# A change to a kernel

A Trainium2 kernel in raw Bass. Each change is traced through the code before it is run; then its result is given, and at the end why.

## The inputs

The reference program's inputs, by name, type and shape:

~~~text
x: float32 [8, 256, 512]
ctx_512: float32 [8, 256, 128]
L0_attn_W_qkv: float32 [512, 4096]
L0_attn_W_z: float32 [512, 2048]
L0_attn_W_b: float32 [512, 16]
L0_attn_W_a: float32 [512, 16]
L0_attn_conv_w: float32 [4096, 4]
L0_attn_dt_bias: float32 [16]
L0_attn_A_log: float32 [16]
L0_attn_norm_weight: float32 [128]
L0_attn_W_out: float32 [2048, 512]
L0_xattn_Wc: float32 [512, 512]
L0_xattn_bc: float32 [512]
L0_ffn_w_gate: float32 [2048, 512]
L0_ffn_w_up: float32 [2048, 512]
L0_ffn_w_down: float32 [512, 2048]
~~~

## The kernel

This version passes the check below. Parts that the changes do not touch are left out, as marked.

~~~python
from contextlib import ExitStack
import concourse.bass as bass
from concourse import mybir
F32 = mybir.dt.float32
F32R = mybir.dt.float32r
F16 = mybir.dt.float16
BF16 = mybir.dt.bfloat16
F8 = mybir.dt.float8e4
I32 = mybir.dt.int32
ALU = mybir.AluOpType
ACT = mybir.ActivationFunctionType
AX_X = mybir.AxisListType.X
P = 128
B, T, D = 8, 256, 512
KT = D // P
TT = B * T // P
HK, HV, DK = 8, 16, 128
PAIRS = B // 2
STEPS = HK * PAIRS
# ... lines 20 to 25 stand in the diff
def bcast(ap, dim, n):
    u = ap.unsqueeze(dim)
    shape = list(u.shape)
    shape[dim] = n
    return u.to_broadcast(shape)
def clear_semaphores(nc, first, last):
# ... lines 32 to 37 left out
def prepare(nc, ctx, ident, neg_half, x, W_b, W_a, conv_w, dt_bias, A_log, norm_weight):
    sh = Shared()
    def keep(name, shape, dt):
        return ctx.enter_context(nc.sbuf_tensor(name, shape, dt))
    sh.ident, sh.neg_half = ident, neg_half
    sh.ident16 = keep("ident16", [P, P], F16)
    sh.ones = keep("ones", [P, P], F32)
    sh.mask_ge = keep("mask_ge", [P, P], F32)
    sh.mask_gt = keep("mask_gt", [P, P], F32)
# ... lines 47 to 53 stand in the diff
    sh.norm_half = keep("norm_half", [P, 1], F32)
    sh.gates = keep("gates", [P, 2 * (STEPS + 1), 16], F32)
    with ExitStack() as st:
        def sb(name, shape, dt):
            return st.enter_context(nc.sbuf_tensor(name, shape, dt))
        def ps(name, shape, dt):
            return st.enter_context(nc.psum_tensor(name, shape, dt))
        def sem(name):
            return st.enter_context(nc.semaphore(name))
# ... lines 63 to 75 left out
        blocks = sb("blocks", [P, LEVELS + 2, P], F16)
# ... lines 77 to 94 left out
        x_in, small_in = [sem(f"x_in{k}") for k in range(2)], sem("small_in")
        const, consts_done = sem("const"), sem("consts_done")
        stat, ln_var, rstd_done, xn_done = sem("stat"), sem("ln_var"), sem("rstd_done"), sem("xn_done")
        transposed, xt_done, hi_done, lo_done = sem("transposed"), sem("xt_done"), sem("hi_done"), sem("lo_done")
        ba_ps, ba_done, ba_turned = sem("ba_ps"), sem("ba_done"), sem("ba_turned")
        gate_act, gate_dve, cum_ps = sem("gate_act"), sem("gate_dve"), sem("cum_ps")
        R = TT // 2
        BEFORE = 2
        with nc.Block() as block:
# ... lines 104 to 121 left out
            def _(pool):
# ... lines 123 to 127 left out
                def low_part(i, odd):
                    for k in range(2):
                        pool.wait_ge(hi_done, 2 * i + k + 1)
                        tok = bass.ds((2 * i + k) * P, P)
                        pool.tensor_tensor(sh.xn_lo[:, :, tok], xn_t[:, odd, k, :].rearrange("p (k t) -> p k t", k=KT),
                                           sh.xn_hi[:, :, tok].bitcast(F32), ALU.subtract).then_inc(lo_done, 1)
                pool.memset(sh.ones[:, :], 1.0).then_inc(const, 1)
                pool.memset(sh.neg_half[:, :], -0.5).then_inc(const, 1)
                pool.wait_ge(const, 2)
                pool.affine_select(out=sh.mask_ge[:, :], in_=sh.ones[:, :], compare_op=ALU.is_ge, fill=0.0, base=0,
                                   pattern=[[1, P]], channel_multiplier=-1).then_inc(const, 1)
                pool.wait_ge(const, 3)
                pool.affine_select(out=sh.ident[:, :], in_=sh.mask_ge[:, :], compare_op=ALU.is_ge, fill=0.0, base=0,
                                   pattern=[[-1, P]], channel_multiplier=1).then_inc(consts_done, 1)
                pool.sem_inc(lo_done, BEFORE)
# ... lines 143 to 150 left out
                pool.affine_select(out=sh.mask_gt[:, :], in_=sh.ones[:, :], compare_op=ALU.is_gt, fill=0.0, base=0,
                                   pattern=[[1, P]], channel_multiplier=-1).then_inc(const, 1)
                pool.affine_select(out=sh.mask_lt[:, :], in_=sh.ones[:, :], compare_op=ALU.is_gt, fill=0.0, base=0,
                                   pattern=[[-1, P]], channel_multiplier=1).then_inc(consts_done, 1)
                pool.memset(blocks[:, :, :], 1.0).then_inc(const, 1)
                pool.wait_ge(const, 5)
                for l in range(LEVELS + 1):
                    m = 2 ** l
                    v = blocks[:, l, :].rearrange("p (c w) -> p c w", w=m)
                    pool.affine_select(out=v, in_=v, compare_op=ALU.is_ge, fill=0.0, base=0,
                                       pattern=[[-m, P // m], [0, m]], channel_multiplier=1).then_inc(const, 1)
                pool.wait_ge(const, 5 + LEVELS + 1)
                for l in range(LEVELS + 1):
                    m = 2 ** l
                    v = blocks[:, l, :].rearrange("p (c w) -> p c w", w=m)
                    pool.affine_select(out=v, in_=v, compare_op=ALU.is_ge, fill=0.0, base=m - 1,
# ... lines 167 to 176 stand in the diff
                    for k in range(2):
                        dve.wait_ge(x_in[k], 16 * (i + 1))
                        dve.bn_stats(stats[:, k, :], x_sb[:, bass.ds(2 * i + k, 1), :].rearrange("p a d -> p (a d)"))
                    dve.drain()
                    for k in range(2):
                        dve.bn_aggr(moments[:, odd, k, :], stats[:, k, :]).then_inc(stat, 1)
                    for k in range(2):
# ... lines 184 to 186 left out
                        dve.tensor_scalar(var_eps[:, odd, k:k + 1], moments[:, odd, k, 1:2], LN_EPS, None,
                                          ALU.add).then_inc(ln_var, 1)
                def normalise(i, odd):
                    for k in range(2):
# ... lines 191 to 193 left out
                        dve.tensor_scalar(xn[:, k, :], x_sb[:, bass.ds(2 * i + k, 1), :].rearrange("p a d -> p (a d)"),
                                          moments[:, odd, k, 0:1], rstd[:, odd, k:k + 1],
                                          ALU.subtract, ALU.mult).then_inc(xn_done, 1)
# ... lines 197 to 220 left out
                dve.tensor_tensor(y[:, :, :], ps_ba[:, :, HV:], bcast(bias_row[:, :], 1, TT), ALU.add).then_inc(gate_dve, 1)
                dve.wait_ge(gate_act, 3)
                dve.tensor_scalar(beta[:, :, :], beta[:, :, :], 0.5, 0.5, ALU.mult, ALU.add).then_inc(gate_dve, 1)
                dve.tensor_scalar(u[:, :, :], ya[:, :, :], 1.0, None, ALU.add).then_inc(gate_dve, 1)
                dve.wait_ge(gate_dve, 3)
                dve.tensor_scalar(um1[:, :, :], u[:, :, :], -1.0, None, ALU.add).then_inc(gate_dve, 1)
# ... lines 227 to 229 left out
                dve.tensor_tensor(um1[:, :, :], um1[:, :, :], is0[:, :, :], ALU.add).then_inc(gate_dve, 1)
# ... lines 231 to 236 left out
                dve.tensor_tensor(ln_u[:, :, :], ln_u[:, :, :], is0[:, :, :], ALU.add).then_inc(gate_dve, 1)
# ... lines 238 to 240 left out
                dve.scalar_tensor_tensor(out=y[:, :, :], in0=y[:, :, :], scalar=0.0, in1=ln_u[:, :, :],
                                         op0=ALU.max, op1=ALU.add).then_inc(gate_dve, 1)
                dve.wait_ge(gate_dve, 11)
                dve.tensor_tensor(g[:, :, :], y[:, :, :], bcast(e_alog[:, :], 1, TT), ALU.mult).then_inc(gate_dve, 1)
# ... lines 245 to 249 left out
                dve.tensor_tensor(g_lo[:, :, :], g[:, :, :], g_hi[:, :, :].bitcast(F32), ALU.subtract).then_inc(gate_dve, 1)
# ... lines 251 to 260 left out
            def _(pe):
                def transposes(i):
                    for k in range(2):
# ... lines 264 to 266 left out
                        for c in range(KT):
                            last = pe.transpose(ps_t[k][:, c * P:(c + 1) * P], xn[:, k, c * P:(c + 1) * P], sh.ident[:, :])
# ... lines 269 to 276 left out
                pe.sem_inc(ba_ps, BEFORE)
# ... lines 278 to 288 left out
                for t in range(TT):
                    last = pe.transpose(ps_ba[:, t, :], ba_t[:, t, :], sh.ident[0:2 * HV, 0:2 * HV])
# ... lines 291 to 297 left out
            def _(act):
                def copy_turned(i, odd):
                    for k in range(2):
# ... lines 301 to 303 left out
                        act.activation(xn_t[:, odd, k, :], ps_t[k][:, :], ACT.Copy).then_inc(xt_done, 1)
                def copy_gates(i, odd):
                    act.wait_ge(ba_ps, i + 1 + BEFORE)
                    act.activation(ba_t[:, bass.ds(2 * i, 2), :], ps_bat[odd][:, :, :], ACT.Copy).then_inc(ba_done, 1)
                act.sem_inc(ba_done, BEFORE)
# ... lines 309 to 330 left out
def delta_rule(nc, sh, W_qkv, W_z, out_t):
    with ExitStack() as st:
        def sb(name, shape, dt):
            return st.enter_context(nc.sbuf_tensor(name, shape, dt))
        def sem(name):
            return st.enter_context(nc.semaphore(name))
# ... lines 337 to 341 left out
        S = range(2)
# ... lines 343 to 366 left out
        decay = [sb(f"decay{s}", [P, 4, P], F32) for s in S]
        kk_diag = [sb(f"kk_diag{s}", [P, 2, P], F32) for s in S]
        qk_diag = [sb(f"qk_diag{s}", [P, 2, P], F32) for s in S]
        kk_off = [sb(f"kk_off{s}", [P, P], F32) for s in S]
        qk_off = [sb(f"qk_off{s}", [P, P], F32) for s in S]
# ... lines 372 to 382 stand in the diff
        v = [sb(f"v{s}", [P, 4, P], F32) for s in S]
        w = [sb(f"w{s}", [P, 4, P], F32) for s in S]
        o = [sb(f"o{s}", [P, 4, P], F32) for s in S]
        w_decayed, o_off = kk_diag, qk_diag
        o_out = [sb(f"o_out{s}", [P, 2, T], F32) for s in S]
# ... lines 388 to 392 left out
        bank_a = [st.enter_context(nc.psum_tensor(f"bank_a{s}", [P, 4, P], F32)) for s in S]
        bank_b = [st.enter_context(nc.psum_tensor(f"bank_b{s}", [P, 4, P], F32)) for s in S]
        bank_c = [st.enter_context(nc.psum_tensor(f"bank_c{s}", [P, 4, P], F32)) for s in S]
        w_in = [sem(f"w_in{i}") for i in range(RAW)]
        w_hi_done, w_lo_done = sem("w_hi_done"), sem("w_lo_done")
        proj_ps = sem("proj_ps")
        proj_ev = sem("proj_ev")
        conv = sem("conv")
        th_done, silu_done = sem("th_done"), sem("silu_done")
        sq_done, ss_ps, ss_done, rn_done = sem("sq_done"), sem("ss_ps"), sem("ss_done"), sem("rn_done")
        r_split, diag_done, rk_ps, k_done = sem("r_split"), sem("diag_done"), sem("rk_ps"), sem("k_done")
        z_th_done, z_mul, z_done = sem("z_th_done"), sem("z_mul"), sem("z_done")
# ... lines 405 to 413 stand in the diff
        w_ps, w0_done, aw_ps, res_done, w_done = two("w_ps"), two("w0_done"), two("aw_ps"), two("res_done"), two("w_done")
        wd_done, yz_ps, v2_done, vr_done, off_done = (two("wd_done"), two("yz_ps"), two("v2_done"), two("vr_done"),
                                                      two("off_done"))
        o_ps, o0_done, o1_done, oss_done, ovar = two("o_ps"), two("o0_done"), two("o1_done"), two("oss_done"), two("ovar")
        opow, oscale, on_done, ot_ps, out_done, out_dma = (two("opow"), two("oscale"), two("on_done"), two("ot_ps"),
                                                           two("out_done"), two("out_dma"))
        with nc.Block() as zero:
            @zero.sync
            def _(sp):
# ... lines 423 to 425 left out
                for s in S:
                    sp.sem_inc(out_dma[s], 16 * FIRST)
            @zero.tensor
            def _(pe):
                pe.sem_inc(rk_ps, FIRST)
            @zero.scalar
            def _(act):
                for s in S:
                    act.sem_inc(o0_done[s], FIRST)
            @zero.gpsimd
            def _(pool):
                pool.memset(qkv[:, :, :], 0.0)
                pool.memset(z_silu[:, :, :], 0.0)
                pool.memset(k_unit[:, :], 0.0)
# ... lines 440 to 445 stand in the diff
            def _(dve):
                dve.memset(conv_in[:, :, :, :], 0.0)
                for z in (z_raw, z_th):
                    dve.memset(z[:, :, :], 0.0)
                dve.memset(q_scale[:, :, :], 0.0)
                for done in (conv, k_done, *o1_done, *res_done):
                    dve.sem_inc(done, FIRST)
        with nc.Block() as block:
# ... lines 454 to 484 left out
            def _(pe):
                def project(n, g, p, first, last):
                    tok = bass.ds(N2 * p, N2)
                    for part in range(first, last):
                        j, k = part // KT, part % KT
                        if k == 0:
# ... lines 491 to 493 left out
                            elif j < 4:
# ... lines 495 to 497 left out
                        cols = slice(P * j, P * j + P)
# ... lines 499 to 513 left out
                def scores(n):
                    pe.wait_ge(k_done, n + FIRST)
                    blocks = [(slice(T * s, T * s + P), slice(T * s + P, T * s + T), slice(T * s, T * s + T)) for s in S]
                    for s in S:
                        b0, b1, both = blocks[s]
                        pe.wait_ge(o0_done[s], n + FIRST)
                        pe.matmul(bank_a[s][:, 0:2, :], k_unit[:, b0], k_unit[:, both], start=True, stop=True)
                        pe.matmul(bank_a[s][:, 2, :], k_unit[:, b1], k_unit[:, b1], start=True,
                                  stop=True).then_inc(kk_ps[s], 1)
                    for s in S:
                        b0, b1, both = blocks[s]
                        pe.wait_ge(res_done[s], 2 * n + FIRST)
                        pe.matmul(bank_b[s][:, 0:2, :], k_unit[:, b0], qkv[:, 0, both], start=True, stop=True)
                        pe.matmul(bank_b[s][:, 2, :], k_unit[:, b1], qkv[:, 0, b1], start=True,
                                  stop=True).then_inc(qk_ps[s], 1)
                def values(n):
                    for s in S:
                        pe.wait_ge(kk_off_done[s], n + 1)
                        pe.wait_ge(silu_done, 3 * n + 1)
                        for hb in range(4):
                            k, e = hb // 2, hb % 2
                            at = T * s + P * k
                            last = pe.transpose(bank_a[s][:, hb, :], qkv[:, 2 + e, at:at + P], sh.ident[:, :])
                        last.then_inc(v_ps[s], 1)
                def first_inverse(n):
# ... lines 539 to 554 stand in the diff
                        pe.wait_ge(r_done[s], LEVELS * n + l + 1)
                        if l == 0:
# ... lines 557 to 571 stand in the diff
                    else:
                        pe.wait_ge(vr_done[s], n + 1)
                    for e in range(2):
                        last = pe.matmul(bank_c[s][:, e, :], inv_r[s][:, 2 * k + e, :], v_r[s][:, e, :],
                                         start=True, stop=True)
                    last.then_inc(w_ps[s], 1)
                def residual(n, k, s):
# ... lines 579 to 583 left out
                    for e in range(2):
                        last = pe.matmul(bank_b[s][:, e, :], ia_t[s][:, 2 * k + e, :], w[s][:, 2 * k + e, :],
                                         start=True, stop=True)
                    last.then_inc(aw_ps[s], 1)
                def correct(n, k, s):
                    pe.wait_ge(res_done[s], 2 * n + k + 1 + FIRST)
                    for e in range(2):
                        last = pe.matmul(bank_c[s][:, e, :], inv_r[s][:, 2 * k + e, :], resid[s][:, e, :],
                                         start=True, stop=True)
                    last.then_inc(w_ps[s], 1)
                def between(n, s):
                    pe.wait_ge(wd_done[s], n + 1)
                    pe.matmul(bank_b[s][:, 0:2, :], kk_off[s][:, :], w_decayed[s][:, :, :], start=True, stop=True)
                    pe.matmul(bank_b[s][:, 2:4, :], qk_off[s][:, :], w_decayed[s][:, :, :], start=True,
                              stop=True).then_inc(yz_ps[s], 1)
                def outputs(n, k, s):
                    pe.wait_ge(w_done[s], 2 * n + k + 1)
                    bank = bank_c[s] if k else bank_a[s]
                    for e in range(2):
                        last = pe.matmul(bank[:, e, :], attn_t[s][:, 2 * k + e, :], w[s][:, 2 * k + e, :],
# ... lines 604 to 617 left out
                def to_channels(n, projects):
                    for s in S:
# ... lines 620 to 622 left out
                        for e in range(2):
                            for k in range(2):
                                last = pe.transpose(proj[s][:, (2 * e + k) * P:(2 * e + k + 1) * P], o[s][:, 2 * k + e, :],
                                                    sh.ident[:, :])
                        last.then_inc(ot_ps[s], 1)
                def step(n, g, p):
# ... lines 629 to 638 left out
                    for l in range(LEVELS):
# ... lines 640 to 680 left out
            def _(act):
                def tile_copy(n, j):
                    act.wait_ge(proj_ps, TILES * n + j + 1)
                    src = proj[j % 2][:, :]
                    if j < 4:
                        by_batch = src.rearrange("p (b t) -> p b t", b=2)
                        act.wait_ge(conv, CONVS * n + FIRST)
                        act.activation(conv_in[:, j, :, TAPS - 1:], by_batch, ACT.Copy)
                        act.wait_ge(*((qk_ps[1], n + 1) if j < 2 else (v_ps[1], n + 1)))
                        act.activation(qkv[:, j, :].rearrange("p (b t) -> p b t", b=2), by_batch, ACT.Copy,
                                       scale=taps[:, j, TAPS - 1:]).then_inc(proj_ev, 1)
                    else:
                        act.wait_ge(z_done, n + 1 + FIRST)
                        act.activation(z_raw[:, j - 4, :], src, ACT.Copy).then_inc(proj_ev, 1)
                def split(g, j):
                    act.wait_ge(w_in[j % RAW], 16 * (TILES // RAW * g + j // RAW + 1))
                    act.activation(w_hi[:, :, P * j:P * j + P], w_raw[j % RAW][:, :, :], ACT.Copy).then_inc(w_hi_done, 1)
                def squares(n):
                    for s in S:
# ... lines 700 to 706 stand in the diff
                    for s in S:
                        act.wait_ge(d_ps[s], n + 1)
                        act.activation(decay[s][:, :, :], proj[s][:, :].rearrange("p (h t) -> p h t", h=4),
                                       ACT.Exp).then_inc(decay_done[s], 1)
                    squares(n)
# ... lines 712 to 714 left out
                    for s in S:
                        act.wait_ge(kk_done[s], n + 1)
                        act.activation(kk_off[s][:, :], bank_a[s][:, 1, :], ACT.Copy).then_inc(kk_off_done[s], 1)
                    for s in S:
                        act.wait_ge(qk_done[s], n + 1)
                        act.activation(qk_off[s][:, :], bank_b[s][:, 1, :], ACT.Copy).then_inc(qk_off_done[s], 1)
                    if project:
# ... lines 722 to 746 stand in the diff
                            if l == 3:
                                act.wait_ge(conv, CONVS * n + CONVS // 2 + FIRST)
                                act.wait_ge(silu_done, 3 * n + 1)
                                act.activation(th[:, :, :], qkv[:, 0:2, :], ACT.Tanh).then_inc(th_done, 1)
                            if next_g is not None and l in (0, 1, 5):
                                split(next_g, l if l < 2 else 2)
                    def w_copy(k):
                        for s in S:
                            act.wait_ge(w_ps[s], 4 * n + 2 * k + 1)
                            act.activation(w[s][:, 2 * k:2 * k + 2, :], bank_c[s][:, 0:2, :],
                                           ACT.Copy).then_inc(w0_done[s], 1)
                    w_copy(0)
                    if project:
                        act.wait_ge(silu_done, 3 * n + 3)
                        act.activation(th[:, :, :], qkv[:, 0:2, :], ACT.Square).then_inc(sq_done, 1)
# ... lines 762 to 764 left out
                    for s in S:
                        act.wait_ge(v2_done[s], n + 1)
                        act.activation(v_r[s][:, :, :], v[s][:, 2:4, :], ACT.Copy).then_inc(vr_done[s], 1)
                    for s in S:
                        for e in range(2):
                            last = act.activation(o_off[s][:, e, :], bank_b[s][:, 2 + e, :], ACT.Copy,
# ... lines 771 to 777 left out
                    for s in S:
                        act.wait_ge(o_ps[s], 2 * n + 1)
                        act.activation(o[s][:, 0:2, :], bank_a[s][:, 0:2, :], ACT.Copy).then_inc(o0_done[s], 1)
# ... lines 781 to 792 left out
            def _(dve):
                def tap(n, j, k):
# ... lines 795 to 800 left out
                    dve.scalar_tensor_tensor(out=out, in0=conv_in[:, j, :, k:k + T], scalar=taps[:, j, k:k + 1], in1=out,
                                             op0=ALU.mult, op1=ALU.add).then_inc(conv, 1)
                def silu(n, i):
                    tiles, places = (slice(2, 4), slice(0, 2)) if i == 0 else (slice(i - 1, i), slice(i - 1, i))
                    dve.wait_ge(th_done, 2 * n + (1 if i == 0 else 2))
                    dve.scalar_tensor_tensor(out=qkv[:, tiles, :], in0=th[:, places, :], scalar=1.0, in1=qkv[:, tiles, :],
                                             op0=ALU.add, op1=ALU.mult).then_inc(silu_done, 1)
                def split(j, count):
                    dve.wait_ge(w_hi_done, count)
                    cols = slice(P * j, P * j + P)
                    dve.tensor_tensor(w_lo[:, :, cols], w_raw[j % RAW][:, :, :], w_hi[:, :, cols].bitcast(F32),
                                      ALU.subtract).then_inc(w_lo_done, 1)
# ... lines 813 to 817 left out
                def variances(n):
                    for s in S:
                        dve.wait_ge(oss_done[s], n + 1)
                        dve.wait_ge(gate_done, 4 * n + 1)
                        dve.tensor_tensor(o_var[s][:, :].rearrange("p (k e) -> p k e", k=2),
                                          o_ss[s][:, :].rearrange("p (k e) -> p k e", k=2),
                                          bcast(q_last[:, 1, 2 * s:2 * s + 2], 2, 2), ALU.mult).then_inc(ovar[s], 1)
                    for s in S:
                        dve.wait_ge(ovar[s], 2 * n + 1)
                        dve.tensor_scalar(o_var[s][:, :], o_var[s][:, :], 1.0 / DK, EPS, ALU.mult, ALU.add).then_inc(ovar[s], 1)
# ... lines 828 to 846 left out
                def step(n, project, next_g):
                    for s in S:
                        dve.wait_ge(kk_ps[s], n + 1)
                        dve.tensor_tensor(kk_diag[s][:, :, :], bank_a[s][:, 0:3:2, :], bcast(sh.mask_gt[:, :], 1, 2),
                                          ALU.mult).then_inc(kk_done[s], 1)
                        dve.wait_ge(decay_done[s], n + 1)
                        dve.wait_ge(kk_done[s], n + 1)
                        dve.wait_ge(ia_done[s], n + FIRST)
                        for hb in range(4):
                            last = dve.scalar_tensor_tensor(out=a_t[s][:, hb, :], in0=decay[s][:, hb, :],
                                                            scalar=gate[:, s, hb:hb + 1], in1=kk_diag[s][:, hb // 2, :],
# ... lines 858 to 865 stand in the diff
                    variances(n)
                    for s in S:
                        dve.wait_ge(qk_ps[s], n + 1)
                        dve.tensor_tensor(qk_diag[s][:, :, :], bank_b[s][:, 0:3:2, :], bcast(sh.mask_ge[:, :], 1, 2),
                                          ALU.mult).then_inc(qk_done[s], 1)
                    silu(n, 0)
                    def attention(s):
                        dve.wait_ge(qk_done[s], n + 1)
                        for hb in range(4):
                            dve.scalar_tensor_tensor(out=attn_t[s][:, hb, :], in0=decay[s][:, hb, :],
                                                     scalar=gate[:, s, hb:hb + 1], in1=qk_diag[s][:, hb // 2, :],
                                                     op0=ALU.mult, op1=ALU.mult)
                    if project:
                        tap(n, 0, 0)
# ... lines 880 to 887 stand in the diff
                            attention(0)
                        if project:
                            if l in (1, 2):
                                tap(n, 1, l - 1)
                                tap(n, 0, l)
# ... lines 893 to 899 left out
                    def take_residual(k):
                        for s in S:
                            dve.wait_ge(aw_ps[s], 2 * n + k + 1)
                            dve.tensor_tensor(resid[s][:, 0:2, :], v[s][:, 2 * k:2 * k + 2, :], bank_b[s][:, 0:2, :],
                                              ALU.subtract).then_inc(res_done[s], 1)
                    def add_correction(k, s):
                        dve.wait_ge(w_ps[s], 4 * n + 2 * k + 2)
                        wk = w[s][:, 2 * k:2 * k + 2, :]
                        dve.tensor_tensor(wk, wk, bank_c[s][:, 0:2, :], ALU.add).then_inc(w_done[s], 1)
# ... lines 909 to 924 left out
                    if project:
                        dve.wait_ge(ss_ps, n + 1)
                        dve.tensor_scalar(sumsq[:, :], proj[0][:, 0:8], EPS, None, ALU.add).then_inc(ss_done, 1)
                    v_tap(2, 2)
                    for s in S:
                        dve.wait_ge(yz_ps[s], n + 1)
                        for e in range(2):
                            last = dve.scalar_tensor_tensor(out=v[s][:, 2 + e, :], in0=bank_b[s][:, e, :],
                                                            scalar=gate[:, s, 4 + e:5 + e], in1=v[s][:, 2 + e, :],
                                                            op0=ALU.mult, op1=ALU.add)
# ... lines 935 to 949 left out
                    for s in S:
                        dve.wait_ge(o_ps[s], 2 * n + 2)
                        dve.wait_ge(off_done[s], n + 1)
                        dve.tensor_tensor(o[s][:, 2:4, :], bank_c[s][:, 0:2, :], o_off[s][:, :, :],
                                          ALU.subtract).then_inc(o1_done[s], 1)
# ... lines 955 to 974 left out
            def _(pool):
                def normalise(n):
# ... lines 977 to 979 left out
                    for s in S:
                        pool.wait_ge(opow[s], n + 1)
                        pool.tensor_tensor(o_scale[s][:, :].rearrange("p (k e) -> p k e", k=2),
                                           o_pow[s][:, :].rearrange("p (k e) -> p k e", k=2),
                                           bcast(q_last[:, 0, 2 * s:2 * s + 2], 2, 2), ALU.mult).then_inc(oscale[s], 1)
                    for s in S:
                        pool.wait_ge(oscale[s], n + 1)
                        pool.tensor_tensor(o[s][:, :, :], o[s][:, :, :], bcast(o_scale[s][:, :], 2, P),
# ... lines 988 to 994 left out
                def step(n, project):
                    normalise(n)
                    for s in S:
                        pool.wait_ge(a_done[s], n + 1)
                        pool.tensor_tensor(ia_t[s][:, :, :], a_t[s][:, :, :], bcast(sh.ident[:, :], 1, 4),
                                           ALU.add).then_inc(ia_done[s], 1)
# ... lines 1001 to 1003 left out
                    pool.tensor_tensor(z_silu[:, :, :], z_th[:, :, :], z_raw[:, :, :], ALU.add).then_inc(z_done, 1)
                    if project:
# ... lines 1006 to 1015 left out
                        pool.tensor_tensor(r_lo[:, :], r_norm[:, 4:8], r_hi[:, :].bitcast(F32), ALU.subtract).then_inc(r_split, 1)
# ... lines 1017 to 1028 left out
def attend(nc, ident, neg_half, x, ctx_in, out_t, W_out, Wc, bc, w_gate, w_up, w_down, x2_dram, xq_dram, wq_dram):
    HEADS, GROUPS, HD = 16, 4, 32
# ... lines 1031 to 1041 left out
    with ExitStack() as st:
        def sb(name, shape, dt):
            return st.enter_context(nc.sbuf_tensor(name, shape, dt))
        def sem(name):
            return st.enter_context(nc.semaphore(name))
        def two(name):
            return [sem(f"{name}{u}") for u in U]
# ... lines 1049 to 1102 left out
        wo_in = [sem(f"wo_in{i}") for i in range(4)]
        wo_hi_done, wo_lo_done = sem("wo_hi_done"), sem("wo_lo_done")
        wc_in, wc_ps, wc_t_done, wc_hi_done, wc_done = (sem("wc_in"), sem("wc_ps"), sem("wc_t_done"), sem("wc_hi_done"),
                                                        sem("wc_done"))
        k_zero, ctx_k_in, ctx_v_in, rep_done, k_ps, k_done = (sem("k_zero"), sem("ctx_k_in"), sem("ctx_v_in"),
                                                              sem("rep_done"), sem("k_ps"), sem("k_done"))
        o_in, o_hi_done, o_lo_done, o_used = two("o_in"), two("o_hi_done"), two("o_lo_done"), sem("o_used")
# ... lines 1110 to 1121 left out
        wq_in, wq_dma = [sem(f"wq_in{i}") for i in range(RAW)], two("wq_dma")
        wq_blocks, wq_scaled, wq_steps, wq_round, wq_done = (sem("wq_blocks"), sem("wq_scaled"), sem("wq_steps"),
                                                             sem("wq_round"), sem("wq_done"))
# ... lines 1125 to 1129 left out
        with nc.Block() as block:
            @block.sync
            def _(sp):
# ... lines 1133 to 1150 left out
                def load_chunk(b, i):
# ... lines 1152 to 1154 left out
                    if i < 4:
                        rows = (w_gate, w_up)[i // 2].rearrange("(n p) d -> n p d", p=P)
# ... lines 1157 to 1250 left out
            def _(pe):
# ... lines 1252 to 1275 left out
                def keys(b, half):
# ... lines 1277 to 1281 left out
                    for i in range(2):
                        for k in range(2):
                            rows = k_rep[:, k, 2 * half + i, :, :].rearrange("p j d -> p (j d)")
# ... lines 1285 to 1383 left out
            def _(act):
                def split(b, u, e):
                    act.wait_ge(o_in[e], 16 * (2 * b + u + 1))
                    act.wait_ge(*((y_ps[1 - u], b + u) if e else (o_used, 2 * b + u)))
                    act.activation(o_hi[e][:, :, :], o_raw[e][:, :, :], ACT.Copy).then_inc(o_hi_done[e], 1)
# ... lines 1389 to 1395 left out
                def queries(b, u):
                    act.wait_ge(t_ps[u], b + 1)
                    act.wait_ge(s_ps[u], GROUPS * b)
                    act.activation(q_t[u][:, :, :], ps_t[:, :].rearrange("p (k t) -> p k t", k=KT),
                                   ACT.Copy).then_inc(q_done[u], 1)
                def keys(b, half):
# ... lines 1402 to 1404 left out
                    for j in range(PER):
                        rows = slice(HD * j, HD * j + HD)
# ... lines 1407 to 1421 left out
                def turned(b, c, u):
                    act.wait_ge(pt_ps[u], GROUPS * b + c + 1)
                    act.wait_ge(pv_ps[u], GROUPS * b + c)
                    act.activation(probs_t[u][:, 0, :, :].rearrange("p j s -> p (j s)"), ps_s[u][0][:, :],
                                   ACT.Copy).then_inc(pt0_done[u], 1)
                def mixed(b, u):
                    act.wait_ge(pv_ps[u], GROUPS * (b + 1))
                    act.wait_ge(c_ps[u], b)
                    act.activation(mix_hi[u][:, :, :], ps_v[u][:, :, :], ACT.Copy).then_inc(mhi_done[u], 1)
# ... lines 1431 to 1458 left out
                for i in range(WP):
                    act.wait_ge(wo_in[i % 4], 16 * (i // 4 + 1))
                    act.activation(wo_hi[:, 2 * i:2 * i + 2, :], wo_raw[i % 4], ACT.Copy).then_inc(wo_hi_done, 1)
# ... lines 1462 to 1466 left out
                for o in range(KT):
# ... lines 1468 to 1472 left out
                    act.activation(turned_rows, ps_t[:, :].rearrange("p (k t) -> p k t", k=KT), ACT.Copy).then_inc(wc_t_done, 1)
                    act.wait_ge(wc_t_done, o + 1)
                    act.activation(wc_hi[:, :, cols], turned_rows, ACT.Copy).then_inc(wc_hi_done, 1)
# ... lines 1476 to 1493 left out
            def _(dve):
                def split(b, u, e):
                    dve.wait_ge(o_hi_done[e], 2 * b + u + 1)
                    dve.tensor_tensor(o_lo[e][:, :, :], o_raw[e][:, :, :], o_hi[e][:, :, :].bitcast(F32),
                                      ALU.subtract).then_inc(o_lo_done[e], 1)
                def residual(b, u):
# ... lines 1500 to 1502 left out
                    dve.tensor_tensor(x1[u][:, :], x_in[u][:, :], ps_y[:, :], ALU.add).then_inc(x1_done[u], 1)
                def variance(b, u):
# ... lines 1505 to 1509 left out
                    dve.tensor_scalar(var_eps[u][:, :], moments[u][:, 1:2], LN_EPS, None, ALU.add).then_inc(var_done[u], 1)
# ... lines 1511 to 1533 left out
                def mixed(b, u):
                    dve.wait_ge(mhi_done[u], b + 1)
                    dve.tensor_tensor(mix_lo[u][:, :, :], ps_v[u][:, :, :], mix_hi[u][:, :, :].bitcast(F32),
                                      ALU.subtract).then_inc(mlo_done[u], 1)
                def finish(b, u):
# ... lines 1539 to 1541 left out
                    dve.tensor_tensor(x2[u][:, :], ps_t[:, :], x1b[u][:, :], ALU.add).then_inc(x2_done[u], 1)
                def token_variance(b, u):
# ... lines 1544 to 1548 left out
                    dve.tensor_scalar(q_var[u][:, :], q_moments[u][:, 1:2], LN_EPS, None, ALU.add).then_inc(q_var_done[u], 1)
# ... lines 1550 to 1650 left out
                for i in range(WP):
                    dve.wait_ge(wo_hi_done, i + 1)
                    part = slice(2 * i, 2 * i + 2)
                    dve.tensor_tensor(wo_lo[:, part, :], wo_raw[i % 4], wo_hi[:, part, :].bitcast(F32),
                                      ALU.subtract).then_inc(wo_lo_done, 1)
# ... lines 1656 to 1660 left out
                for o in range(KT):
                    dve.wait_ge(wc_hi_done, o + 1)
                    cols = slice(P * o, P * o + P)
                    dve.tensor_tensor(wc_lo[:, :, cols], wc_t[o % 2][:, :].rearrange("p (k t) -> p k t", k=KT),
                                      wc_hi[:, :, cols].bitcast(F32), ALU.subtract).then_inc(wc_done, 1)
# ... lines 1666 to 1690 left out
            def _(pool):
# ... lines 1692 to 1695 left out
                def bias(b, u):
                    pool.wait_ge(x1_done[u], b + 1)
                    pool.wait_ge(x2_done[u], b)
                    pool.tensor_tensor(x1b[u][:, :], x1[u][:, :], bc_row[:, :], ALU.add).then_inc(x1b_done[u], 1)
# ... lines 1700 to 1712 left out
                def chunk(b, i):
                    scales = b is not None
                    n = CHUNKS * b + i if scales else B * CHUNKS
                    if scales:
# ... lines 1717 to 1719 left out
                        pool.tensor_tensor(by_block(wq_y[i % 2][:, :]), by_block(wq_raw[i % RAW][:, :]),
                                           bcast(wq_inv[i % 2][:, :], 2, QB), ALU.mult).then_inc(wq_scaled, 1)
                    if not scales or not isinstance(b, int) or n > 0:
# ... lines 1723 to 1726 left out
                        pool.tensor_tensor(wq_t[:, :], wq_y[j][:, :], wq_step[:, :], ALU.add).then_inc(wq_round, 1)
                        pool.wait_ge(wq_round, 2 * n - 1)
                        pool.tensor_tensor(wq_t[:, :], wq_t[:, :], wq_step[:, :], ALU.subtract).then_inc(wq_round, 1)
# ... lines 1730 to 1773 left out
def feed_forward(nc, ident_f32, x2_dram, xq_dram, wq_dram, out):
    I = 4 * D
# ... lines 1776 to 1783 left out
    with ExitStack() as st:
        def sb(name, shape, dt):
            return st.enter_context(nc.sbuf_tensor(name, shape, dt))
        def sem(name):
            return st.enter_context(nc.semaphore(name))
        def two(name):
            return [sem(f"{name}{u}") for u in U]
        ident = sb("ident_b", [P, P], BF16)
# ... lines 1792 to 1811 left out
        id_done = sem("id_done")
        wgu_in, wd_in = [sem(f"wgu_in{i}") for i in range(B)], [sem(f"wd_in{i}") for i in range(B)]
        wt_ps, wt_done = two("wt_ps"), two("wt_done")
        xq_in, x2_in, y_dma = two("xqf_in"), two("x2f_in"), two("y_dma")
        xq_ps, xqt_done = sem("xq_ps"), sem("xqt_done")
        g_ps, silu_done, in_done = sem("g_ps"), sem("gsilu_done"), sem("in_done")
        i_blocks, i8_done, iq_done = sem("i_blocks"), [two(f"i8_done{u}") for u in U], sem("iq_done")
        iq_ps, iqt_done = two("iq_ps"), two("iqt_done")
        d_ps, y_done = sem("dn_ps"), sem("y_done")
# ... lines 1821 to 1837 left out
        with nc.Block() as block:
# ... lines 1839 to 1945 left out
            def _(act):
                def tokens(m, u):
# ... lines 1948 to 1951 left out
                    act.activation(xq_t[u][:, :, :], ps_x[:, :, :], ACT.Copy).then_inc(xqt_done, 1)
# ... lines 1953 to 1958 left out
                def turned(m, u, h):
# ... lines 1960 to 1963 left out
                    act.activation(iq_t[u][:, HALF * h:HALF * h + HALF, :], ps_q[h][:, :, :], ACT.Copy).then_inc(iqt_done[h], 1)
                def slot(m, u, this, last, following):
# ... lines 1966 to 1977 left out
                    if isinstance(m, int) and 2 * m + u == 0:
                        for b in range(0, B, 2):
                            act.wait_ge(wt_ps[0], B + b // 2 + 1)
                            act.activation(down_t[:, 2 * b:2 * b + 2, :],
                                           ps_q[0][:, :, :].rearrange("p (k r) c -> p k (r c)", k=2),
                                           ACT.Copy).then_inc(wt_done[0], 1)
# ... lines 1984 to 1988 left out
            def _(dve):
# ... lines 1990 to 2016 left out
                def residual(m, u):
# ... lines 2018 to 2021 left out
                    dve.tensor_tensor(y[u][:, :], ps_d[:, :], x2[u][:, :], ALU.add).then_inc(y_done, 1)
# ... lines 2023 to 2044 left out
            def _(pool):
                pool.tensor_copy(ident[:, :], ident_f32[:, :]).then_inc(id_done, 1)
# ... lines 2047 to 2055 left out
def decoder(nc, x, ctx_512, W_qkv, W_z, W_b, W_a, conv_w, dt_bias, A_log, norm_weight, W_out, Wc, bc, w_gate, w_up, w_down,
# ... lines 2057 to 2061 left out
    with ExitStack() as always:
        ident = always.enter_context(nc.sbuf_tensor("ident", [P, P], F32))
# ... lines 2064 to 2091 left out
~~~

## The check

Each version is built for the chip and then run in the instruction-level simulator with its race detector on. The run must end, and the outputs must be finite and agree with the reference within bounds. A version can fail by a data race, a semaphore race, a deadlock, NaN or inf, wrong values, a read of memory that it has not written, or a refusal by the build. The simulator fills memory that was never written with NaN and refuses most reads of bytes that still belong to an earlier tile. The race detector takes semaphore waits and drains, with what follows from them, as order. Queue order serves between TensorE's matmuls and transposes, except in the row-tile case below; on another engine it does not order a compute instruction's write after an earlier compute instruction's read, whatever the distance. It also counts as data races, when nothing orders them, two engines on one PSUM bank and 32-partition quadrant, reads included; two matmuls from different row tiles of one tiling mode into one bank and quadrant; and two Pool instructions in which different Q7 cores both read or both write the same 16 partitions, the cores being counted from each operand's start partition. A wait on an engine's compute instruction covers its earlier compute instructions. Most reads of SBUF or PSUM bytes last written under another tensor's name are refused, padding included.

## Change 1, to the kernel above

~~~diff
--- before.py
+++ after.py
@@ -20,6 +20,8 @@
 W_COLS = 6 * P
 TAPS = 4
 LEVELS = 6
+H = P // 2
+HALVES = (slice(0, H), slice(H, P))
 LN_EPS = 1e-5
 EPS = 1e-6
 MAX_DECAY = 1e4
@@ -47,7 +49,7 @@
     sh.mask_lt = keep("mask_lt", [P, P], F32)
     sh.ones_r = keep("ones_r", [P, P], F32R)
     sh.mask_lt_r = keep("mask_lt_r", [P, P], F32R)
-    sh.join_mask = keep("join_mask", [P, LEVELS + 1, P], F16)
+    sh.join_mask = keep("join_mask", [P, LEVELS, H], F16)
     sh.xn_hi = keep("xn_hi", [P, KT, B * T], F32R)
     sh.xn_lo = keep("xn_lo", [P, KT, B * T], F32R)
     sh.conv_half = keep("conv_half", [P, 4 * HK, TAPS], F32)
@@ -167,10 +169,15 @@
                                        pattern=[[m, P // m], [0, m]], channel_multiplier=-1).then_inc(const, 1)
                 pool.wait_ge(const, 5 + 2 * (LEVELS + 1))
                 pool.tensor_copy(sh.ident16[:, :], blocks[:, 0, :]).then_inc(const, 1)
-                pool.tensor_tensor(sh.join_mask[:, :, :], blocks[:, 0:LEVELS + 1, :], blocks[:, 1:, :],
-                                   ALU.subtract).then_inc(const, 1)
-                pool.wait_ge(const, 7 + 2 * (LEVELS + 1))
-                pool.tensor_tensor(sh.join_mask[:, :, :], sh.join_mask[:, :, :], bcast(sh.ident16[:, :], 1, LEVELS + 1), ALU.add)
+                made = 6 + 2 * (LEVELS + 1)
+                for rows in HALVES:
+                    pool.wait_ge(const, made)
+                    pool.tensor_tensor(sh.join_mask[rows, :, :], blocks[rows, 0:LEVELS, rows], blocks[rows, 1:LEVELS + 1, rows],
+                                       ALU.subtract).then_inc(const, 1)
+                    pool.wait_ge(const, made + 1)
+                    pool.tensor_tensor(sh.join_mask[rows, :, :], sh.join_mask[rows, :, :],
+                                       bcast(sh.ident16[rows, rows], 1, LEVELS), ALU.add).then_inc(const, 1)
+                    made += 2
             @block.vector
             def _(dve):
                 def variance(i, odd):
@@ -372,11 +379,13 @@
         a_t = [sb(f"a_t{s}", [P, 4, P], F32) for s in S]
         ia_t = [sb(f"ia_t{s}", [P, 4, P], F32) for s in S]
         attn_t = [sb(f"attn_t{s}", [P, 4, P], F32) for s in S]
-        a_half = [sb(f"a_half{s}", [P, 4, P], F16) for s in S]
+        a_half = [sb(f"a_half{s}", [P, 4, H], F16) for s in S]
+        a_low = [sb(f"a_low{s}", [P, 4, H], F16) for s in S]
         g_mask = [sb(f"g_mask{s}", [P, 2, 4, P], F32R) for s in S]
-        inv_t = [sb(f"inv_t{s}", [P, 4, P], F16) for s in S]
-        inv = [sb(f"inv{s}", [P, 4, P], F16) for s in S]
-        i_less_r = [sb(f"i_less_r{s}", [P, 4, P], F16) for s in S]
+        inv_t = [sb(f"inv_t{s}", [P, 4, H], F16) for s in S]
+        inv = [sb(f"inv{s}", [P, 4, H], F16) for s in S]
+        i_less_r = [sb(f"i_less_r{s}", [P, 4, H], F16) for s in S]
+        squared = [sb(f"squared{s}", [P, 4, P], F32) for s in S]
         inv_r = [sb(f"inv_r{s}", [P, 4, P], F32R) for s in S]
         v_r = [sb(f"v_r{s}", [P, 2, P], F32R) for s in S]
         resid = v_r
@@ -405,9 +414,12 @@
         gate_done = sem("gate_done")
         def two(name):
             return [sem(f"{name}{s}") for s in S]
+        def folded(bank):
+            return bank[:, 0:2, :].rearrange("p a (h c) -> p (a h) c", h=2)
         kk_ps, qk_ps, d_ps, mask_done = two("kk_ps"), two("qk_ps"), two("d_ps"), two("mask_done")
         kk_done, qk_done, kk_off_done, qk_off_done = two("kk_done"), two("qk_done"), two("kk_off_done"), two("qk_off_done")
         decay_done, a_done, half_done, ia_done = two("decay_done"), two("a_done"), two("half_done"), two("ia_done")
+        low_done, quarter_go = two("low_done"), sem("quarter_go")
         v_ps, v_done, x0_done, t0_ps = two("v_ps"), two("v_done"), two("x0_done"), two("t0_ps")
         r_ps, r_done, x_ps, x_done, t_ps, t_done = (two("r_ps"), two("r_done"), two("x_ps"), two("x_done"), two("t_ps"),
                                                     two("t_done"))
@@ -440,6 +452,7 @@
                 pool.memset(r_norm[:, :], 0.0)
                 for s in S:
                     pool.memset(o[s][:, :, :], 0.0)
+                    pool.memset(inv_r[s][:, :, :].bitcast(F32), 0.0)
                 for done in (z_done, z_mul, *ia_done):
                     pool.sem_inc(done, FIRST)
             @zero.vector
@@ -539,16 +552,26 @@
                     for s in S:
                         pe.wait_ge(x0_done[s], n + 1)
                         pe.wait_ge(qk_off_done[s], n + 1)
+                        pe.sem_inc(quarter_go, 1)
                         for hb in range(4):
-                            last = pe.transpose(bank_b[s][:, :, :].bitcast(F16)[:, hb // 2, P * (hb % 2):P * (hb % 2) + P],
-                                                inv_t[s][:, hb, :], sh.ident16[:, :])
+                            for rows in HALVES:
+                                last = pe.transpose(bank_b[s][rows, 0, :].bitcast(F16)[:, H * hb:H * hb + H],
+                                                    inv_t[s][rows, hb, :], sh.ident16[rows, rows])
                         last.then_inc(t0_ps[s], 1)
                 def level_r(n, l):
                     for s in S:
                         pe.wait_ge(t_done[s], LEVELS * n + l + 1)
+                        if l == LEVELS - 1:
+                            pe.wait_ge(low_done[s], n + 1)
+                        pe.sem_inc(quarter_go, 1)
                         for hb in range(4):
-                            last = pe.matmul(bank_c[s][:, hb, :], a_half[s][:, hb, :], inv[s][:, hb, :],
-                                             start=True, stop=True)
+                            if l == LEVELS - 1:
+                                last = pe.matmul(folded(bank_c[s])[H:, hb, :], a_low[s][0:H, hb, :], inv[s][0:H, hb, :],
+                                                 start=True, stop=True)
+                            else:
+                                for rows in HALVES:
+                                    last = pe.matmul(folded(bank_c[s])[rows, hb, :], a_half[s][rows, hb, :],
+                                                     inv[s][rows, hb, :], start=True, stop=True)
                         last.then_inc(r_ps[s], 1)
                 def level_x(n, l):
                     for s in S:
@@ -557,15 +580,23 @@
                             pe.wait_ge(v_done[s], n + 1)
                         else:
                             pe.wait_ge(x_done[s], LEVELS * n + l)
-                        for hb in range(4):
-                            last = pe.matmul(bank_a[s][:, hb, :], i_less_r[s][:, hb, :], inv_t[s][:, hb, :],
-                                             start=True, stop=True)
-                        last.then_inc(x_ps[s], 1)
-                        if l < LEVELS - 1:
+                        pe.sem_inc(quarter_go, 1)
+                        if l == LEVELS - 1:
                             for hb in range(4):
-                                last = pe.matmul(bank_b[s][:, hb, :], inv_t[s][:, hb, :], i_less_r[s][:, hb, :],
+                                last = pe.matmul(folded(bank_a[s])[0:H, hb, :], i_less_r[s][H:, hb, :], inv_t[s][H:, hb, :],
                                                  start=True, stop=True)
+                            last.then_inc(x_ps[s], 1)
+                        else:
+                            for hb in range(4):
+                                for rows in HALVES:
+                                    last = pe.matmul(folded(bank_b[s])[rows, hb, :], inv_t[s][rows, hb, :],
+                                                     i_less_r[s][rows, hb, :], start=True, stop=True)
                             last.then_inc(t_ps[s], 1)
+                            for hb in range(4):
+                                for rows in HALVES:
+                                    last = pe.matmul(folded(bank_a[s])[rows, hb, :], i_less_r[s][rows, hb, :],
+                                                     inv_t[s][rows, hb, :], start=True, stop=True)
+                            last.then_inc(x_ps[s], 1)
                 def solve(n, k, s):
                     if k == 0:
                         pe.wait_ge(x_done[s], LEVELS * (n + 1))
@@ -700,7 +731,7 @@
                         act.wait_ge(o0_done[s], n + FIRST)
                         act.wait_ge(o1_done[s], n + FIRST)
                         for hb in range(4):
-                            last = act.activation(inv_r[s][:, hb, :], o[s][:, hb, :], ACT.Square,
+                            last = act.activation(squared[s][:, hb, :], o[s][:, hb, :], ACT.Square,
                                                   accum_out=o_ss[s][:, hb:hb + 1])
                         last.then_inc(oss_done[s], 1)
                 def step(n, project, next_g):
@@ -722,25 +753,33 @@
                         tile_copy(n, 0)
                     for s in S:
                         act.wait_ge(t0_ps[s], n + 1)
-                        act.activation(inv[s][:, :, :].rearrange("p (a h) c -> p a (h c)", a=2),
-                                       bank_b[s][:, 0:2, :].bitcast(F16), ACT.Copy).then_inc(t_done[s], 1)
+                        act.activation(inv[s][:, :, :].rearrange("p h c -> p (h c)"),
+                                       bank_b[s][:, 0, :].bitcast(F16), ACT.Copy).then_inc(t_done[s], 1)
                     for s in S:
                         act.wait_ge(v_ps[s], n + 1)
                         act.activation(v_r[s][:, :, :], bank_a[s][:, 0:2, :], ACT.Copy)
                         act.activation(v[s][:, :, :], bank_a[s][:, :, :], ACT.Copy).then_inc(v_done[s], 1)
+                    for s in S:
+                        act.wait_ge(a_done[s], n + 1)
+                        act.activation(a_low[s][0:H, :, :], a_t[s][0:H, :, H:], ACT.Copy).then_inc(low_done[s], 1)
                     if project:
                         tile_copy(n, 1)
                     for l in range(LEVELS):
                         for s in S:
                             if l < LEVELS - 1:
                                 act.wait_ge(t_ps[s], (LEVELS - 1) * n + l + 1)
-                                act.activation(inv[s][:, :, :], bank_b[s][:, :, :], ACT.Copy).then_inc(t_done[s], 1)
+                                act.activation(inv[s][:, :, :], folded(bank_b[s]), ACT.Copy).then_inc(t_done[s], 1)
                         for s in S:
                             act.wait_ge(x_ps[s], LEVELS * n + l + 1)
-                            if l < LEVELS - 1:
-                                act.activation(inv_t[s][:, :, :], bank_a[s][:, :, :], ACT.Copy).then_inc(x_done[s], 1)
+                            if l < LEVELS - 2:
+                                act.activation(inv_t[s][:, :, :], folded(bank_a[s]), ACT.Copy).then_inc(x_done[s], 1)
+                            elif l == LEVELS - 2:
+                                for rows in HALVES:
+                                    act.activation(inv_r[s][rows, :, rows], folded(bank_a[s])[rows, :, :], ACT.Copy)
+                                act.activation(inv_t[s][H:, :, :], folded(bank_a[s])[H:, :, :], ACT.Copy).then_inc(x_done[s], 1)
                             else:
-                                act.activation(inv_r[s][:, :, :], bank_a[s][:, :, :], ACT.Copy).then_inc(x_done[s], 1)
+                                act.activation(inv_r[s][0:H, :, H:], folded(bank_a[s])[0:H, :, :],
+                                               ACT.Copy).then_inc(x_done[s], 1)
                         if project:
                             if l in (2, 4):
                                 tile_copy(n, 1 + l // 2)
@@ -858,8 +897,10 @@
                                                             op0=ALU.mult, op1=ALU.mult)
                         last.then_inc(a_done[s], 1)
                         dve.wait_ge(a_done[s], n + 1)
-                        dve.tensor_tensor(a_half[s][:, :, :], a_t[s][:, :, :], bcast(sh.ident[:, :], 1, 4),
-                                          ALU.add).then_inc(half_done[s], 1)
+                        for rows in HALVES:
+                            last = dve.tensor_tensor(a_half[s][rows, :, :], a_t[s][rows, :, rows],
+                                                     bcast(sh.ident[rows, rows], 1, 4), ALU.add)
+                        last.then_inc(half_done[s], 1)
                         dve.wait_ge(half_done[s], n + 1)
                         dve.tensor_tensor(inv_t[s][:, :, :], a_half[s][:, :, :], bcast(sh.join_mask[:, 0, :], 1, 4),
                                           ALU.mult).then_inc(x0_done[s], 1)
@@ -880,8 +921,12 @@
                     for l in range(LEVELS):
                         for s in S:
                             dve.wait_ge(r_ps[s], LEVELS * n + l + 1)
-                            dve.tensor_tensor(i_less_r[s][:, :, :], bank_c[s][:, :, :],
-                                              bcast(sh.join_mask[:, l + 1, :], 1, 4), ALU.mult).then_inc(r_done[s], 1)
+                            if l == LEVELS - 1:
+                                dve.tensor_scalar(i_less_r[s][H:, :, :], folded(bank_c[s])[H:, :, :], -1.0, None,
+                                                  ALU.mult).then_inc(r_done[s], 1)
+                            else:
+                                dve.tensor_tensor(i_less_r[s][:, :, :], folded(bank_c[s]),
+                                                  bcast(sh.join_mask[:, l + 1, :], 1, 4), ALU.mult).then_inc(r_done[s], 1)
                         if l == 0:
                             gated(n)
                         if l == 5:
~~~

### Trace

1. The hunks in order.
- `H = 64`, `HALVES = (0:64, 64:128)`.
- `join_mask` becomes `[P, 6, 64]`.
- Pool builds `join_mask` per half, waiting on `const` through `made`.
- `a_half`, `inv_t`, `inv`, `i_less_r` become `[P, 4, 64]`; `a_low` and `squared` are new.
- `folded(bank)` views fp32 columns 0..255 of a bank as `[p, 4, 64]`.
- New semaphores `low_done`, `quarter_go`.
- The zero block memsets `inv_r` through `.bitcast(F32)`.
- PE `first_inverse`, `level_r`, `level_x`: per-half transposes and matmuls into `bank_b`, `bank_c`, `bank_a`; `pe.sem_inc(quarter_go, 1)`; `t_ps` now precedes `x_ps`.
- ACT `squares` writes `squared` in place of `inv_r`.
- ACT copies use `folded`, write `a_low`, and write `inv_r` in three blocks.
- DVE builds `a_half` per half; `i_less_r` at level 5 is a negation of partitions 64..127.

2. Pool, the `const` count. The passing code waits for `5 + 2*7 = 19` before the `ident16` copy, which makes 20. `made = 6 + 14 = 20`. First half: wait 20, subtract makes 21, wait 21, add makes 22. Second half: wait 22, 23, end at 24. The printed early increments (two memsets, `mask_ge`, `mask_gt`, `blocks`) total 5, agreeing with `wait_ge(const, 5)`. Each of the four instructions waits for the one before, so no two of them overlap on different Q7 cores. All operands of one instruction start at the same partition, 0 or 64. The new tail is serial.

3. `join_mask` indices. It holds 6 levels, 0..5. DVE reads index 0 for `inv_t` and `l + 1` for `l = 0..4`, which is 1..5. Level 5 uses no mask. `blocks[rows, 1:7, rows]` was written by the `affine_select` loops over `l = 0..6`. Nothing is out of bounds.

4. DVE `a_half`. `a_t[s][rows, :, rows]` and `sh.ident[rows, rows]` start in the same quadrant. The `half_done` increment sits on the second half's instruction, and a wait on it covers the first. `inv_t = a_half * join_mask[:, 0, :]` has shape `[128, 4, 64]` on all sides.

5. PE `first_inverse(0)`, `s = 0`. After `x0_done[0] >= 1` and `qk_off_done[0] >= 1`, eight transposes are issued, `hb` outer and `rows` inner. For `hb = 0`: input `inv_t[0][0:64, 0, :]` with `ident16[0:64, 0:64]`, output `bank_b[0]` partitions 0..63, F16 columns 0..63; then input partitions 64..127, output partitions 64..127. The Trainium skill, "TensorE: Matmul & The Clock Gate", states that the row position follows the operands' SBUF start partition and the column position follows the output's PSUM start partition. So the tiles are (0, 0) and (64, 64): two different row tiles, unordered by the queue, in one bank. Does this collide? The check counts two row tiles into one bank and quadrant. Row tile 0 writes quadrants 0 and 1, row tile 64 writes quadrants 2 and 3. Inside this loop they are disjoint.

6. Earlier writers of `bank_b`. `scores` writes it with full 128-row matmuls, a different tiling mode. `qk_off_done` follows `qk_done`, which follows `qk_ps`, so those matmuls and both readers are finished before the transposes. Output runs are 64 F16 elements starting at byte `128*hb`, even and word aligned.

7. ACT reads `bank_b[s][:, 0, :].bitcast(F16)`, 256 elements by 128 partitions, all written in step 5. It follows `t0_ps`.

8. Levels 0..4. In `level_r` and `level_x` row tile 0 always writes partitions 0..63 and row tile 64 partitions 64..127, in each of the three banks. Every matmul has `start=True, stop=True`, so nothing accumulates. Readers take `folded(...)`, columns 0..255, all written at that level.

9. Level 5 of `level_r` crosses the halves: `a_low[s][0:H]` and `inv[s][0:H]` are row tile 0, and the output is `folded(bank_c[s])[H:]`, quadrants 2 and 3, which row tile 64 wrote at level 4. Are they ordered? For `n = 0`, PE waits `t_done >= 6`. ACT increments `t_done` once for `t0` and once per `l = 0..4`, so the sixth follows `t_ps >= 5` from `level_x(0, 4)`, issued after `level_r(0, 4)`. A wait on that PE instruction covers the earlier ones. That chain also follows `r_done >= 5`, the DVE read of `bank_c`. The crossing is ordered.

10. Level 5 of `level_x`: row tile 64 writes `folded(bank_a[s])[0:H]`. It waits `x_done >= 5`, raised by ACT's last copy at `l = 4` after `x_ps >= 5`. This covers the level 4 matmuls and ACT's two earlier `inv_r` copies out of `bank_a`. Next step, `scores` writes `bank_a` in full mode after `o0_done`.

11. The swapped order in `level_x`. `t_ps` now fires before the `bank_a` matmuls. ACT, after `t_ps`, writes `inv` and reads `bank_b`. The `bank_a` matmuls read `i_less_r` and `inv_t` only, so ACT is clear. Can DVE overwrite `i_less_r` for level `l + 1` while they read it? DVE waits `r_ps` from `level_r(l + 1)`, issued later on PE, which covers them. ACT overwrites `inv_t` after `x_ps`, now last. PE rewrites `bank_b` at `l + 1` after `r_done`, which follows `level_r(l + 1)` and its `t_done` wait.

12. `a_low`. ACT waits `a_done >= n + 1`, reads `a_t[0:64, :, 64:]`, and PE waits `low_done >= n + 1`. Does DVE rewrite `a_t` at step `n + 1` too early? It waited on `r_ps` of level 5, which follows `low_done`. ACT's rewrite of `a_low` follows its wait on `x_ps` of level 5 of step `n`. Both directions hold.

13. `inv_r`. Diagonal blocks are written at `l = 4`, block `[0:64, :, 64:]` at `l = 5`, and block `[64:, :, 0:64]` only by the memset under the name `inv_r`, once; `squares` no longer touches it. The memset writes F32 into a float32r tensor that a matmul consumes. The Trainium skill does not say whether the build accepts this; it is an open risk. The previous step's `correct` reads are covered by the `x_ps` wait. `solve` waits `x_done >= 6(n + 1)`, still six increments a step.

14. `squared` is written only by ACT, a write after a write a step apart, with no read. `quarter_go` is incremented 13 times per `s` per step and no printed line waits on it, so no wait can be met wrongly. Lines 422 to 425 and `clear_semaphores` are left out. SBUF grows by 4096 + 1024 bytes and shrinks by 4096 + 1024, net zero.

15. Values. `inv_t` has the orientation of `a_t`, stored upper triangular: `[[P, Q], [0, R]]` has inverse corner `-P^-1 Q R^-1`. `level_r` gives `Q^T inv_0` with `inv_0 = P^-T`, on partitions 64..127; negated, it is `M = -Q^T P^-T`. `level_x` gives `M^T R^-1 = -P^-1 Q R^-1` on partitions 0..63, stored at columns 64..127. `inv[0:H]` is level 4's result and `inv_t[H:]` is refreshed at `l = 4`. The algebra matches.

16. Weighing. No fault is certain. The riskiest new access is row tile 0 writing quadrants 2 and 3 of `bank_c` at level 5, closed by `pe.wait_ge(t_done[s], LEVELS * n + l + 1)`. Remaining risks are a bank conflict among the half tiles and a refusal of the F32 memset or the offset transpose. The forecast is a pass.

Verdict before the run: it passes the check (chance of passing: 62 in 100).

### Result

The version passed the check. It also gave the right result on a Trainium2 chip.

## Why change 1 passed

A near version failed with a data race:

~~~text
RaceCondition: Serialization hazard (Pool instruction with Q7 core 4 writing SBUF partitions 64-79 then Pool instruction with Q7 core 0 writing SBUF partitions 64-79): the earlier instruction is Pool instruction #68 and engine Pool is only synchronized with Pool instructions through #63 when the current instruction issues; two Q7 cores both reading, or both writing, the same 16 SBUF partitions at the same time can corrupt data and hang the Pool engine (seen on trn2 hardware). Make the Pool engine wait for the earlier instruction's completion before it issues the current one.
Earlier instruction:
I-761 :  PL Memset out=[dt.float32@o0_set:[[512, 128], [1, 512]]] mode=Const constant=0 
[cut]
~~~

From that version to this one:

~~~diff
--- before.py
+++ after.py
@@ -386,5 +386,5 @@
         inv = [sb(f"inv{s}", [P, 4, H], F16) for s in S]
         i_less_r = [sb(f"i_less_r{s}", [P, 4, H], F16) for s in S]
-        squared = sb("squared", [P, P], F32)
+        squared = [sb(f"squared{s}", [P, 4, P], F32) for s in S]
         inv_r = [sb(f"inv_r{s}", [P, 4, P], F32R) for s in S]
         v_r = [sb(f"v_r{s}", [P, 2, P], F32R) for s in S]
@@ -453,5 +453,5 @@
                 for s in S:
                     pool.memset(o[s][:, :, :], 0.0)
-                    pool.memset(inv_r[s][H:, :, 0:H].bitcast(F32), 0.0)
+                    pool.memset(inv_r[s][:, :, :].bitcast(F32), 0.0)
                 for done in (z_done, z_mul, *ia_done):
                     pool.sem_inc(done, FIRST)
@@ -732,5 +732,5 @@
                         act.wait_ge(o1_done[s], n + FIRST)
                         for hb in range(4):
-                            last = act.activation(squared[:, :], o[s][:, hb, :], ACT.Square,
+                            last = act.activation(squared[s][:, hb, :], o[s][:, hb, :], ACT.Square,
                                                   accum_out=o_ss[s][:, hb:hb + 1])
                         last.then_inc(oss_done[s], 1)
~~~

The tightest place was the new memset in the Pool part of the `zero` block, which follows `pool.memset(o[s][:, :, :], 0.0)` with no wait. It holds because `pool.memset(inv_r[s][:, :, :].bitcast(F32), 0.0)` starts at partition 0, like every printed memset there. Core 4 therefore writes partitions 64-79 in each of them.

The near version cleared only the block that nothing else writes, `inv_r[s][H:, :, 0:H]`, which starts at partition 64. The check counts cores from each operand's start partition, so core 0 writes partitions 64-79, while core 4 writes them in I-761, the memset of `o0_set`. The message has Pool synchronized through #63 and the earlier instruction at #68. The later instruction is cut off; it is likely the `inv_r[0]` memset.

The rule comes from the message and the check: two different Q7 cores must not both write the same 16 partitions unordered, even in different tensors. The near version on a chip: not run.

The second-half `join_mask` instructions also start at partition 64. There `pool.wait_ge(const, made)` and `pool.wait_ge(const, made + 1)` serialize them.

The trace in hindsight. One detail is false: step 14 counts line 422 among the left-out lines, but that line, `def _(sp):`, is printed, and only lines 423 to 425 are left out there. Steps 5, 9 and 10 decided the forecast: the half tiles write disjoint quadrants, and the level 5 crossings are ordered by `t_done >= 6` and `x_done >= 5`.

One risk went unchecked. Step 13 looked at the `inv_r` memset for coverage and dtype, but not for its Pool neighbours. Step 2 applied the Q7 core test to `join_mask` only.

Step 14's finding on `quarter_go` rested on left-out lines, as it said. The result settles step 16's doubts: the build accepted the F32 memset of a float32r tensor and the offset transposes, the detector reported no bank conflict, and the chip run gave the right result.

To carry over. When a change adds a Pool instruction, even a memset of an unrelated tensor, compare its start partition with that of its unwaited Pool neighbours. If the starts differ and the partitions overlap, look for a wait on the earlier instruction's completion.
